# A change to a kernel

A Trainium2 kernel in raw Bass. Each change is traced through the code before it is run; then its result is given, and at the end why.

## The inputs

From the reference program:

~~~python
kernel_name = 'mk_adaln_d1_jaxref_r4_683526'
_drawn_inputs = setup_inputs
def setup_inputs(seed: int=0):
    np.random.seed(seed)
    _w = jnp.asarray
    def _L0_attn_setup():
        import jax, jax.numpy as jnp
        import numpy as np
        import math
        B, T, E = (1, 512, 256)
        H = 16
        D = E // H
        L = 64
        key = jax.random.key(seed)
        ks = jax.random.split(key, 7)
        s = lambda fan: 1.0 / math.sqrt(fan)
        return {'hidden_states': jax.random.normal(ks[0], (B, T, E), dtype=jnp.float32), 'Wq': jax.random.normal(ks[1], (E, E), dtype=jnp.float32) * s(E), 'Wk_down': jax.random.normal(ks[2], (L, E), dtype=jnp.float32) * s(E), 'Wv_down': jax.random.normal(ks[3], (L, E), dtype=jnp.float32) * s(E), 'q_to_latent': jax.random.normal(ks[4], (H, D, L), dtype=jnp.float32) * s(D), 'v_up': jax.random.normal(ks[5], (H, L, D), dtype=jnp.float32) * s(L), 'Wout': jax.random.normal(ks[6], (E, E), dtype=jnp.float32) * s(E)}
    _L0_attn_in = _L0_attn_setup()
    def _L0_ffn_setup():
        import jax, jax.numpy as jnp
        import numpy as np
        import math
        E = 16
        TOP_K = 2
        D = 256
        F = 1024
        SH = 512
        key = jax.random.key(seed)
        ks = jax.random.split(key, 10)
        s = lambda k, shape, fan: jax.random.normal(k, shape, jnp.float32) / np.sqrt(fan)
        return {'x': jax.random.normal(ks[0], (32, 64, D), jnp.float32), 'gate_w': s(ks[1], (E, D), D), 'up_w': s(ks[2], (E, F, D), D), 'up_b': s(ks[3], (E, F), D), 'gw': s(ks[4], (E, F, D), D), 'gb': s(ks[5], (E, F), D), 'down_w': s(ks[6], (E, D, F), F), 'down_b': s(ks[7], (E, D), F), 'sh_gate_w': s(ks[8], (SH, D), D), 'sh_up_w': s(ks[9], (SH, D), D), 'sh_down_w': s(jax.random.fold_in(key, 11), (D, SH), SH)}
    _L0_ffn_in = _L0_ffn_setup()
    _L0_c = _w((lambda *s: np.random.randn(*s).astype(np.float32) * 0.05)(8, 256))
    _L0_wmod = _w((lambda *s: np.random.randn(*s).astype(np.float32) * 0.05)(256, 6 * 256) * 256 ** (-0.5))
    _d = {'L0_attn_hidden_states': _L0_attn_in['hidden_states'], 'L0_attn_Wq': _L0_attn_in['Wq'], 'L0_attn_Wk_down': _L0_attn_in['Wk_down'], 'L0_attn_Wv_down': _L0_attn_in['Wv_down'], 'L0_attn_q_to_latent': _L0_attn_in['q_to_latent'], 'L0_attn_v_up': _L0_attn_in['v_up'], 'L0_attn_Wout': _L0_attn_in['Wout'], 'L0_ffn_gate_w': _L0_ffn_in['gate_w'], 'L0_ffn_up_w': _L0_ffn_in['up_w'], 'L0_ffn_up_b': _L0_ffn_in['up_b'], 'L0_ffn_gw': _L0_ffn_in['gw'], 'L0_ffn_gb': _L0_ffn_in['gb'], 'L0_ffn_down_w': _L0_ffn_in['down_w'], 'L0_ffn_down_b': _L0_ffn_in['down_b'], 'L0_ffn_sh_gate_w': _L0_ffn_in['sh_gate_w'], 'L0_ffn_sh_up_w': _L0_ffn_in['sh_up_w'], 'L0_ffn_sh_down_w': _L0_ffn_in['sh_down_w'], 'L0_c': _L0_c, 'L0_wmod': _L0_wmod}
    _x0 = _d['L0_attn_hidden_states']
    _d['L0_attn_hidden_states'] = jax.random.normal(jax.random.fold_in(jax.random.key(seed), 1), (8, 512, 256), dtype=_x0.dtype)
    del _x0
    return _d
def setup_inputs(seed=0):
    import zlib
    import numpy as np
    out = dict(_drawn_inputs(seed))
    spreads = {}
    factors = {'L0_ffn_up_b': 5.241, 'L0_ffn_gb': 5.091, 'L0_ffn_down_b': 6.25}
    for name, (base, spread) in spreads.items():
        noise = np.random.default_rng([zlib.crc32(name.encode()), seed]).standard_normal(out[name].shape)
        drawn = base * np.exp(spread * noise) if base else spread * noise
        out[name] = jnp.asarray(drawn.astype(out[name].dtype))
    for name, factor in factors.items():
        out[name] = (out[name] * factor).astype(out[name].dtype)
    return out
~~~

## The kernel

This version passes the check below. Parts that the changes do not touch are left out, as marked.

~~~python
from contextlib import ExitStack
import concourse.bass as bass
from concourse import mybir
ALU = mybir.AluOpType
ACT = mybir.ActivationFunctionType
F32 = mybir.dt.float32
F32R = mybir.dt.float32r
BF16 = mybir.dt.bfloat16
I32 = mybir.dt.int32
U32 = mybir.dt.uint32
NB = 8
T = 512
D = 256
NH = 16
DH = 16
NU = 16
NE = 16
F = 1024
SH = 512
# ... lines 20 to 23 left out
NP = 6
# ... lines 25 to 29 left out
BANK = {"sc": 0, "q0": 0, "k0": 1, "q1": 1, "k1": 0, "h2a": 0, "v0": 1, "v1": 1, "h2b": 0, "hTa": 0, "hTb": 0, "outa": 1,
        "outb": 0, "p0": 0, "p1": 1, "s2": 1, "h0": 1, "h1": 0, "s0": 1, "o0": 0, "o1": 1, "h2": 0, "h3": 1, "s1": 0}
ORDER = []
for _b in range(NB):
    for _m in range(4):
        ORDER.append(("glu", _b, _m))
# ... lines 36 to 42 stand in the diff
    def dram(name, shape, dt=F32):
        return nc.dram_tensor(name, shape, dt).ap()
    def at(name, addr, shape, dt=F32):
        return nc.alloc_sbuf_tensor_at(name, shape, dt, offset=addr)
    held = ExitStack()
    def sem(name):
        return held.enter_context(nc.semaphore(name))
    def kn(src):
        return src.rearrange("(k p) n -> p k n", p=128)
    LB = held.enter_context(nc.psum_tensor("LB", [128, 1536], F32))
    MB = held.enter_context(nc.psum_tensor("MB", [128, 1536], F32))
# ... lines 54 to 73 left out
    X = at("X", 29568, [128, 4, 4, D])
    HT = [at(f"HT{i}", 45952 + 2048 * i, [128, 512]) for i in range(2)]
    DN = [at(f"DN{i}", 50048 + 2048 * i, [128, 512]) for i in range(2)]
    D8 = [at(f"D8{i}", 54144 + 128 * i, [128, 32]) for i in range(2)]
    nf = at("nf", 54400, [128, 512])
    HNh = at("HNh", 56448, [128, 2, 512], F32R)
    HNl = at("HNl", 60544, [128, 2, 512], F32R)
    BT = [at(f"BT{i}", 64640 + 3072 * i, [128, 3, D]) for i in range(2)]
    tf = at("tf", 70784, [128, 2, D])
    th = at("th", 72832, [128, 4, D])
    H2 = at("H2", 76928, [128, 4, D])
    h2 = at("h2", 81024, [128, 2, 2, 512], F32R)
# ... lines 86 to 100 left out
    KS = at("KS", 167584, [128, 8, 512], F32R)
# ... lines 102 to 108 left out
    P = [at(f"P{i}", 194848 + 5120 * i, [128, 1280]) for i in range(NP)]
# ... lines 110 to 138 left out
    WG = [WG0, [at(f"WG1{p}", 91136 + 8192 * i, [128, 2, F], F32R) for i, p in enumerate("hl")]]
    WU = [WU0, [at(f"WU1{p}", 107520 + 8192 * i, [128, 2, F], F32R) for i, p in enumerate("hl")]]
    WR = [at("WR0", 123904, [128, 2048]), at("WR1", 140288, [128, 2048])]
    XT = [at("XT0", 132096, [128, 2, 2, 512], F32R), at("XT1", 148480, [128, 2, 2, 512], F32R)]
# ... lines 143 to 154 left out
    shG, shU = [w[:, :, 0:SH] for w in WG[1]], [w[:, :, 0:SH] for w in WU[1]]
# ... lines 156 to 159 left out
    c_us = [sem(f"c_us{i}") for i in range(2)]
    c_rd = [sem(f"c_rd{i}") for i in range(2)]
    c_hd = [sem(f"c_hd{i}") for i in range(2)]
    c_bt = [sem(f"c_bt{i}") for i in range(2)]
    c_gt, c_tab, c_h2d, c_xd = (sem(n) for n in ("c_gt", "c_tab", "c_h2d", "c_xd"))
# ... lines 165 to 169 left out
    (p_mod, p_fold, p_rows, p_hT, p_qk, p_v, p_mx, p_mt, p_mm, p_pv, p_out, p_h2T, p_sc) = (sem(n) for n in (
        "p_mod", "p_fold", "p_rows", "p_hT", "p_qk", "p_v", "p_mx", "p_mt", "p_mm", "p_pv", "p_out", "p_h2T", "p_sc"))
    p_gate, p_up, p_down, p_top, p_idx, p_turn = (sem(n) for n in ("p_gate", "p_up", "p_down", "p_top", "p_idx", "p_turn"))
    (a_s, a_rows, a_xh, a_hf, a_st, a_v, a_nm, a_p, a_us, a_hn, a_th, a_h2) = (sem(n) for n in (
        "a_s", "a_rows", "a_xh", "a_hf", "a_st", "a_v", "a_nm", "a_p", "a_us", "a_hn", "a_th", "a_h2"))
    a_sil, a_ht, a_cut, a_xt, a_score = (sem(n) for n in ("a_sil", "a_ht", "a_cut", "a_xt", "a_score"))
    (d_s, d_w, d_modT, d_mod, d_gate, d_mv1, d_hh, d_st, d_mx, d_nm, d_rec, d_tf, d_mv2, d_h2, d_lg) = (sem(n) for n in (
        "d_s", "d_w", "d_modT", "d_mod", "d_gate", "d_mv1", "d_hh", "d_st", "d_mx", "d_nm", "d_rec", "d_tf", "d_mv2",
        "d_h2", "d_lg"))
# ... lines 179 to 181 left out
    (g_ks, g_fill, g_rs1, g_P, g_nf, g_hn, g_x2, g_rs2, g_h2, g_ht) = (sem(n) for n in (
        "g_ks", "g_fill", "g_rs1", "g_P", "g_nf", "g_hn", "g_x2", "g_rs2", "g_h2", "g_ht"))
# ... lines 184 to 189 left out
    def n_glu(b, m):
        return 4 * b + m + 1
# ... lines 192 to 218 left out
    def sync_program(e):
# ... lines 220 to 226 left out
        def stack(u, half):
            base = 64 * (u % 2)
# ... lines 229 to 234 left out
            for kind, dst in ((0, QS), (1, KS)):
                src = ST[2 * (u % 2) + kind]
                for r, part in enumerate((0, 1, 0) if kind == 0 else (0, 0, 1)):
                    e.dma_start(dst[base + 16 * r:base + 16 * r + 16, hs, :].bitcast(F32),
                                src[64 * half:64 * half + 64, part, :].bitcast(F32)).then_inc(c_stack[2 * (u % 2) + half], 16)
        def take_heads(u, g):
            e.wait_ge(a_us, 2 * u + g + 1)
            if u >= 2:
                e.wait_ge(c_rd[u % 2], 16 * (u // 2))
                e.wait_ge(g_nf, u - 1)
            e.dma_start(D8[u % 2][64 * g:64 * g + 64, :], Us[g][1:128:32, :]).then_inc(c_us[g], 16)
            e.dma_start(HT[u % 2][64 * g:64 * g + 64, :], Us[g][0:128:2, :]).then_inc(c_us[g], 16)
        def inverses(u):
            e.wait_ge(d_rec, u + 1)
            e.dma_start(rdD[u].rearrange("h (c t) -> (h c) t", t=32), D8[u % 2][:]).then_inc(c_rd[u % 2], 16)
        def spread_inverses(u):
            e.wait_ge(c_rd[u % 2], 16 * (u // 2 + 1))
            if u >= 2:
                e.wait_ge(g_nf, u - 1)
            e.dma_start(DN[u % 2][:], rdD[u].unsqueeze(1).broadcast_to([8, DH, 512])).then_inc(c_hd[u % 2], 16)
        def store_x2(b):
            e.wait_ge(g_x2, 2 * b + 2)
            e.dma_start(xD[b], X[:, b % 4, :, :]).then_inc(c_xd, 16)
        def store_h2(b):
            e.wait_ge(g_h2, 2 * b + 2)
            e.dma_start(tabv[b][:, :, 0:D], H2[:]).then_inc(c_tab, 16)
            if b + 2 < NB:
                load_bt(b + 2)
        def store_split(b):
            e.wait_ge(d_h2, 2 * b + 2)
            e.dma_start(hD[b], h2[:].bitcast(F32)).then_inc(c_h2d, 16)
# ... lines 266 to 284 left out
        for u in range(NU):
            b, odd = u // 2, u % 2
            for k in range(8):
                if not odd:
                    if b >= 2 and k == 2:
                        store_x2(b - 2)
                    if b >= 2 and k == 5 and b + 2 < NB:
                        e.wait_ge(a_th, 2 * b - 2)
                        e.wait_ge(c_xd, 16 * (b - 1))
# ... lines 294 to 304 left out
                if k == 5 and u:
                    inverses(u - 1)
                if k == 4 and u + 2 < NU:
                    stack(u + 2, 0)
                if k == 6 and u:
                    spread_inverses(u - 1)
                if k == 5:
                    take_heads(u, 0)
                if k == 1 and u:
                    take_heads(u - 1, 1)
                if odd and b >= 2 and k == 4:
# ... lines 316 to 322 stand in the diff
                    e.dma_start(WR[0][:, 0:1024].rearrange("p (k n) -> p k n", k=2), kn(sg)).then_inc(c_wr[0], 16)
                    e.dma_start(WR[0][:, 1024:2048].rearrange("p (k n) -> p k n", k=2), kn(su)).then_inc(c_wr[0], 16)
                if (u, k) == (NU - 2, 7):
                    e.wait_ge(c_h2d, 16)
                    e.wait_ge(p_pv, 4 * (NB - 2) + 4)
                    e.dma_start(XT[0][:].bitcast(F32), hD[0]).then_inc(c_xt[0], 16)
        def load_xl(b):
            if b:
                e.wait_ge(d_eo, 4 * b)
            e.wait_ge(c_xd, 16 * (b + 1))
            e.dma_start(GBt[:], modD[b, 5:6, :].broadcast_to([128, D])).then_inc(c_gbt, 16)
            e.dma_start(XL[:], xD[b]).then_inc(c_xl, 16)
        def load_h(b):
            if b >= 2:
                e.wait_ge(p_up, n_glu(b - 2, 3))
            e.wait_ge(c_h2d, 16 * (b + 1))
            e.dma_start(XT[b % 2][:].bitcast(F32), hD[b]).then_inc(c_xt[b % 2], 16)
        def store_out(b):
            e.wait_ge(d_eo, 4 * b + 4)
            e.dma_start(outv[b], EO[:]).then_inc(c_out, 16)
            if b + 1 < NB:
# ... lines 344 to 352 stand in the diff
            if w == 0:
# ... lines 354 to 362 stand in the diff
                store_split(NB - 1)
            if kind == "glu" and i == 1 and b + 1 < NB:
                load_h(b + 1)
            if w == 12:
                e.wait_ge(d_top, 2)
                for k in range(4):
                    dst = tab.rearrange("(b k p) r -> k p b r", k=4, p=128)[k, :, :, D:D + NE]
                    e.dma_start(dst, PT[:, k * 128:(k + 1) * 128].rearrange("p (b e) -> p b e", e=NE)).then_inc(c_sco, 16)
            if w in range(14, 30, 2):
                load_gate_rows((w - 14) // 2)
            if w == 4:
                e.wait_ge(c_xd, 16 * (NB - 1))
                e.dma_start(VR[:], cpos[:, 512:520]).then_inc(c_pos, 16)
                e.dma_start(VB[:], cpos[:, 1024:1536]).then_inc(c_pos, 16)
            if w == W_PIECES:
                e.wait_ge(d_cut, n_cut(0))
                e.dma_start(WR[0][:].rearrange("p (k n) -> p k n", k=2), kn(gw[0])).then_inc(c_wr[0], 16)
                e.wait_ge(d_cut, n_cut(1))
# ... lines 381 to 387 left out
        def load_db(x_):
            if x_ >= 2:
                e.wait_ge(d_eo, n_edown(x_ - 2, 3))
            e.dma_start(DB[x_ % 2][:], db[x_:x_ + 1, :].broadcast_to([128, D])).then_inc(c_db[x_ % 2], 16)
# ... lines 392 to 399 left out
        e.wait_ge(c_tab, 16 * NB)
        e.wait_ge(c_out, 16 * NB)
    def tensor_program(e):
# ... lines 403 to 408 left out
        def terms3(ps, lh, ll, rh, rl, hook=None):
# ... lines 410 to 414 left out
        def hT(b, c, name):
            e.wait_ge(a_xh, 2 * b + 2)
            ps = spare(name)
# ... lines 418 to 421 left out
        def qk(b, c, kind, name):
            wh, wl = W["wk" if kind else "wq"]
            e.wait_ge(hl_done, 2 * b + 2)
            ps = spare(name)
# ... lines 426 to 434 left out
        def vproj(b, i, name):
            e.wait_ge(hl_done, 2 * b + 2)
            ps = spare(name)
            rows_by_weight(ps, hh, hl, *W["wv"], i).then_inc(p_v, 1)
            free[BANK[name]] = (a_v, 2 * b + i + 1)
        def outproj(b, i, name):
            e.wait_ge(g_hn, 2 * b + 2)
            ps = spare(name)
            rows_by_weight(ps, HNh, HNl, *W["wo"], i).then_inc(p_out, 1)
            free[BANK[name]] = (d_tf, 2 * b + i + 1)
        def h2T(b, c, name):
            e.wait_ge(g_h2, 2 * b + 2)
            ps = spare(name)
            for k in range(4):
                m = e.transpose(ps[:, k * 128:(k + 1) * 128], H2[:, k, c * 128:(c + 1) * 128], ident)
            m.then_inc(p_h2T, 1)
            free[BANK[name]] = (d_h2, 2 * b + c + 1)
        def scores(b, name):
            o = 112 - 16 * b
            e.wait_ge(d_h2, 2 * b + 2)
            ps = spare(name)
            terms3(ps[:], lambda k: GPh[:, k, o:o + 128], lambda k: GPl[:, k, o:o + 128],
                   lambda k: h2[:, 0, k, :], lambda k: h2[:, 1, k, :]).then_inc(p_sc, 1)
            free[BANK[name]] = (d_lg, b + 1)
        def maxima(u, k, pair=None):
            base, n = 64 * (u % 2), n_head(u, k)
            if k % 4 == 0:
                e.wait_ge(c_stack[2 * (u % 2) + k // 4], 96 * (u // 2 + 1))
            for j, i in enumerate((1, 2, 0, 3)):
                if n and j != 2:
                    e.wait_ge(d_mx, 3 * (n - 1) + (1, 2, None, 3)[j])
# ... lines 466 to 471 left out
                m = e.matmul(MB[:, o:o + w], QS[base:base + 48, k, i * 128:(i + 1) * 128],
                             KS[base:base + 48, k, 0:w], start=True, stop=True)
# ... lines 474 to 477 left out
        def put_max(u, half):
            e.wait_ge(d_mx, 3 * n_head(u, 4 * half + 3) + 3 + (1 if u + 1 < NU or half == 0 else 0))
            e.transpose(MB[0:16, 1280:1408], NM[:, half, :], ident).then_inc(p_mt, 1)
# ... lines 481 to 495 stand in the diff
                yield
        def pv(u, g, part):
            b, c = u // 2, u % 2
# ... lines 499 to 547 left out
        for u in range(NU):
            b, odd = u // 2, u % 2
            new, new2, old, old2 = b + 1 < NB, b + 2 < NB, 1 <= b, 2 <= b
            for k in range(8):
# ... lines 552 to 568 left out
                if not odd:
                    if k in (1, 2) and new:
                        qk(b + 1, 0, k - 1, ("q0", "k0")[k - 1])
                    if k == 3 and b >= 3:
                        scores(b - 3, "sc")
                    if k in (6, 7) and new:
                        qk(b + 1, 1, k - 6, ("q1", "k1")[k - 6])
                else:
                    if k == 1 and old2:
                        h2T(b - 2, 0, "h2a")
                    if k in (2, 3) and new:
                        vproj(b + 1, k - 2, f"v{k - 2}")
                    if k == 3 and old2:
# ... lines 582 to 591 stand in the diff
                e.wait_ge(d_top, 1)
                for k in range(4):
                    m = e.transpose(UB[:, k * 128:(k + 1) * 128], S[:, k * 128:(k + 1) * 128], ident)
                m.then_inc(p_top, 1)
            elif T_BIT <= t < T_SEL - 1:
                e.wait_ge(d_top, t + 1)
                e.matmul(XB[:, 0:1], Gm, cnt, start=True, stop=True).then_inc(p_top, 1)
            elif t == T_SEL:
# ... lines 600 to 602 left out
            elif t == T_TIE:
                e.wait_ge(d_top, t + 1)
                e.matmul(XB[:, 3:4], Lm, PT[:, 511:512], start=True, stop=True).then_inc(p_top, 1)
            elif t == T_POS:
# ... lines 607 to 609 left out
                m.then_inc(p_top, 1)
        def tick():
            ticks[0] += 1
            if ticks[0] > 0 and ticks[0] % 3 == 0:
# ... lines 614 to 619 stand in the diff
            cs = slice(128 * m, 128 * m + 128)
            if n >= 2:
                e.wait_ge(a_sil, n - 1)
            terms3(ps[:, 0:512], lambda k: wg[0][:, k, cs], lambda k: wg[1][:, k, cs], lambda k: xt[:, 0, k, :],
                   lambda k: xt[:, 1, k, :], hook).then_inc(p_gate, 1)
            hook()
            if n >= 2:
                e.wait_ge(d_hf, n - 1)
            terms3(ps[:, 512:1024], lambda k: wu[0][:, k, cs], lambda k: wu[1][:, k, cs], lambda k: xt[:, 0, k, :],
                   lambda k: xt[:, 1, k, :], hook).then_inc(p_up, 1)
            hook()
        def down(n, q, slots, g0, fs, piece=None):
            ps = (LB, MB)[q % 2][:, 1024:1280]
# ... lines 633 to 666 left out
        e.wait_ge(a_p, 2 * 8 * NU)
        e.wait_ge(d_cut, n_cut(0))
        ticks[0] = -1000
# ... lines 670 to 687 stand in the diff
            if w in (44, 45):
                turn(0, w - 44)
# ... lines 690 to 696 stand in the diff
                for q in (2 * i, 2 * i + 1):
                    slots = [4 * (b % 2) + j for j in range(4)]
                    down(n_down(b, q) - 1, q, slots, 4 * b, (0, 1))
                    tick()
                    down(n_down(b, q) - 1, q, slots, 4 * b, (2, 3))
                    tick()
# ... lines 703 to 720 left out
    def scalar_program(e):
# ... lines 722 to 754 left out
        def put_max(u, half):
            e.wait_ge(p_mt, 2 * u + half + 1)
            if u:
                e.wait_ge(d_nm, 2 * u + half - 1)
                e.wait_ge(c_nm[half], 32 * u)
            e.activation(NMh[half][:], MB[0:16, 1280:1408], ACT.Copy, scale=-1.0)
            e.activation(NMf[half][:], MB[0:16, 1280:1408], ACT.Copy, scale=-1.0).then_inc(a_nm, 1)
        def store_max(u, half):
            base = 64 * (u % 2)
            e.wait_ge(d_nm, 2 * u + half + 1)
            if u >= 2:
                e.wait_ge(p_mm, n_main(u - 2, 4 * half + 3))
            for r, part in enumerate((NMh, NMl)):
                e.dma_start(QS[base + 48 + r:base + 49 + r, 4 * half:4 * half + 4, :].rearrange(
                    "p h (i t) -> p (h i) t", t=128).bitcast(F32), part[half][:].bitcast(F32)).then_inc(c_nm[half], 16)
        def main(u, k):
            n = n_head(u, k)
# ... lines 772 to 780 stand in the diff
                e.wait_ge(c_us[g], 32 * u)
            e.activation(Us[g][:], UB[:], ACT.Copy).then_inc(a_us, 1)
        def split_heads(u):
            b, c = u // 2, u % 2
            e.wait_ge(g_nf, u + 1)
            if b:
                e.wait_ge(p_out, 2 * b)
            e.activation(HNh[:, c, :], nf[:], ACT.Copy).then_inc(a_hn, 1)
        def scale2(b, half):
            e.wait_ge(g_rs2, b + 1)
            if b:
                e.wait_ge(g_h2, 2 * b)
            for k in (2 * half, 2 * half + 1):
                m = e.activation(th[:, k, :], X[:, b % 4, k, :], ACT.Identity, bias=nm2[:, k:k + 1], scale=rs2[:, k:k + 1])
            m.then_inc(a_th, 1)
        def h2T(b, c, name):
            e.wait_ge(p_h2T, 2 * b + c + 1)
            if b:
                e.wait_ge(p_sc, b)
                e.wait_ge(c_h2d, 16 * b)
            e.activation(h2[:, 0, c, :], SPARE[BANK[name]][:], ACT.Copy).then_inc(a_h2, 1)
        def cut(p, j):
            (wh, _), rv, ks, cs = cut_of(p, j)
            e.wait_ge(c_wr[p % 2], n_piece(p))
            if p == 0:
                e.wait_ge(p_v, 2 * NB)
                e.wait_ge(c_stack[0], 96 * (NU // 2))
                e.wait_ge(c_stack[1], 96 * (NU // 2))
            elif p in (piece_g(0), piece_u(0)):
                e.wait_ge(p_sc, NB)
                e.wait_ge(c_xd, 16 * NB)
            elif p > 1 and p % 3 == 1:
                e.wait_ge(p_down, n_edown((p - 4) // 3, 0) - 1)
            elif p > 1:
                e.wait_ge(p_up, n_eglu((p - 2) // 3 - 2, 7))
            e.activation(wh[:, ks, cs], rv[:, ks, cs], ACT.Copy).then_inc(a_cut, 1)
        late = []
        def flush():
            if late:
# ... lines 820 to 823 left out
                if n == 0:
                    e.wait_ge(c_us[0], 32 * NU)
                    e.wait_ge(c_us[1], 32 * NU)
                e.activation(HTh[:, slot, :], HF[i][:], ACT.Copy).then_inc(a_ht, 1)
        def glu(n, m, bias, slot, hfree):
            i = m % 2
            e.wait_ge(p_gate, n + 1)
            if n >= 2:
                e.wait_ge(d_hf, n - 1)
            e.activation(SIL[i][:], (LB, MB)[i][:, 0:512], ACT.Silu, bias=bias).then_inc(a_sil, 1)
            flush()
            late.append((n, slot, i, hfree))
        def turn(x_, ck):
            e.wait_ge(p_turn, 2 * x_ + ck + 1)
            e.wait_ge(p_up, n_eglu(x_ - 2, 7) if x_ else n_glu(NB - 2, 3))
            e.activation(XT[x_ % 2][:, 0, ck, :], SPARE[ck][:], ACT.Copy).then_inc(a_xt, 1)
        e.wait_ge(c_ct, 32)
        e.activation(sT, cT, ACT.Exp, scale=-1.0).then_inc(a_s, 1)
# ... lines 842 to 850 left out
        e.activation(modS[:], LB[0:NB, :], ACT.Copy).then_inc(a_rows, 1)
# ... lines 852 to 860 left out
        for u in range(NU):
            b, odd = u // 2, u % 2
            new, new2, old, old2 = b + 1 < NB, b + 2 < NB, 1 <= b, 2 <= b
            for k in range(8):
# ... lines 865 to 877 left out
                if not odd:
# ... lines 879 to 884 left out
                    if k in (3, 4) and old2:
                        scale2(b - 2, k - 3)
                else:
                    if k == 1 and old2:
                        h2T(b - 2, 0, "h2a")
                    if k in (2, 3) and new:
                        vproj(b + 1, k - 2, f"v{k - 2}")
                    if k == 3 and old2:
                        h2T(b - 2, 1, "h2b")
                    if k == 3 and old:
                        split_heads(u - 2)
                    if k in (2, 4) and new2:
# ... lines 897 to 922 stand in the diff
                e.activation(S[:], LG[:], ACT.Exp, scale=-1.0).then_inc(a_score, 1)
            if w in (44, 45):
                turn(0, w - 44)
            if kind == "glu":
                glu(n_glu(b, i) - 1, i, 0.0, 4 * (b % 2) + i, n_down(b - 2, 3) if b >= 2 else 0)
            elif b == NB - 1 and i == 0:
                flush()
            if w >= W_PIECES:
                j = w - W_PIECES
                cut(piece_g(0) + j // 4, j % 4)
# ... lines 933 to 948 left out
    def vector_program(e):
        own = [0]
        def kept(m):
            m.then_inc(d_own, 1)
            own[0] += 1
        def settled():
            e.wait_ge(d_own, own[0])
# ... lines 956 to 959 left out
        def moments(stt, mvt, rst, nmt, done):
# ... lines 961 to 966 left out
            e.tensor_scalar(nmt[:], mvt[:, :, 0], -1.0, None, ALU.mult).then_inc(done, 1)
# ... lines 968 to 974 left out
        def split_weight(n, src):
# ... lines 976 to 981 left out
            e.tensor_tensor(l_, src, h_.bitcast(F32), ALU.subtract).then_inc(d_w, 1)
# ... lines 983 to 987 left out
        def qk(b, c, kind, name):
# ... lines 989 to 991 left out
            e.scalar_tensor_tensor(out=ST[sl][:, 1, :], in0=SPARE[BANK[name]][:], scalar=1.0 if kind else 0.125,
                                   in1=ST[sl][:, 0, :].bitcast(F32), op0=ALU.mult, op1=ALU.subtract).then_inc(d_st, 1)
        def maxima(u, k):
            n = n_head(u, k)
            for bank, blocks in ((2, (1,)), (1, (2, 0)), (0, (3,))):
# ... lines 997 to 1003 left out
                m.then_inc(d_mx, 1)
# ... lines 1005 to 1009 left out
        def inverses(u):
            e.wait_ge(c_us[0], 32 * (u + 1))
            e.wait_ge(c_us[1], 32 * (u + 1))
            e.reciprocal(D8[u % 2][:], D8[u % 2][:]).then_inc(d_rec, 1)
        def outproj(b, i, name):
            e.wait_ge(p_out, 2 * b + i + 1)
            e.wait_ge(c_bt[b % 2], 16 * (b // 2 + 1))
            if 2 * b + i:
                e.wait_ge(g_x2, 2 * b + i)
            e.tensor_tensor(tf[:], SPARE[BANK[name]][:].rearrange("p (k d) -> p k d", k=2),
                            BT[b % 2][:, 0:1, :].broadcast_to([128, 2, D]), ALU.mult).then_inc(d_tf, 1)
# ... lines 1021 to 1027 left out
        def h2T(b, c, name):
            e.wait_ge(a_h2, 2 * b + c + 1)
            e.tensor_tensor(h2[:, 1, c, :], SPARE[BANK[name]][:], h2[:, 0, c, :].bitcast(F32), ALU.subtract).then_inc(d_h2, 1)
        def scores(b, name):
            e.wait_ge(p_sc, b + 1)
            if b:
                e.wait_ge(d_lg, b)
            else:
                e.wait_ge(g_fill, 1)
            e.tensor_tensor(LG[:], LG[:], SPARE[BANK[name]][:], ALU.add).then_inc(d_lg, 1)
# ... lines 1038 to 1042 left out
        e.tensor_tensor(sT, sT, cT, ALU.mult).then_inc(d_s, 1)
# ... lines 1044 to 1048 left out
        e.tensor_scalar(modT[:, 1, :, :], modT[:, 1, :, :], 1.0, None, ALU.add).then_inc(d_modT, 1)
# ... lines 1050 to 1053 left out
        for c in range(2):
            hT(0, c)
            e.wait_ge(d_hh, c + 1)
            e.tensor_tensor(hl[:, c, :], hf[:, c, :], hh[:, c, :].bitcast(F32), ALU.subtract).then_inc(hl_done, 1)
# ... lines 1058 to 1069 left out
        for u in range(NU):
            b, odd = u // 2, u % 2
            new, new2, old, old2 = b + 1 < NB, b + 2 < NB, 1 <= b, 2 <= b
            for k in range(8):
# ... lines 1074 to 1097 left out
                else:
                    if k == 0 and new:
# ... lines 1100 to 1103 left out
                        moments1(b + 2)
                    if k == 2 and old2:
                        h2T(b - 2, 0, "h2a")
                    if k == 4 and old2:
# ... lines 1108 to 1114 stand in the diff
                    e.wait_ge(a_rows, 1)
                    kept(e.scalar_tensor_tensor(out=modA[:], in0=gates, scalar=-1.0, in1=gates, op0=ALU.mult, op1=ALU.max))
                    kept(e.tensor_scalar(modB[:], gates, 0.0, 2.0, ALU.is_ge, ALU.mult))
                    settled()
                    e.tensor_scalar(modA[:], modA[:], 0.25, None, ALU.max)
                    kept(e.tensor_scalar(modB[:], modB[:], -1.0, None, ALU.add))
                    settled()
                    e.tensor_tensor(gates, modA[:], modB[:], ALU.mult)
                    e.tensor_scalar(modS[:, 4 * D:5 * D], modS[:, 4 * D:5 * D], 1.0, None, ALU.add).then_inc(d_mod, 1)
                if (u, k) == (0, 4):
                    split_weight("wo", wor[:])
                    grv = gr.rearrange("p (k n) -> p k n", k=2)
                    e.wait_ge(g_fill, 1)
# ... lines 1128 to 1140 stand in the diff
                e.wait_ge(a_score, 1)
                kept(e.tensor_scalar(S[:], S[:], 1.0, None, ALU.add))
                settled()
                e.reciprocal(S[:], S[:])
                e.tensor_copy(iotab[:], iotaf)
                e.memset(cur, 1 << 29).then_inc(d_top, 1)
            elif t == 1:
                e.wait_ge(p_top, 1)
                e.tensor_copy(PT[:], UB[:]).then_inc(d_top, 1)
            elif t < T_SEL:
# ... lines 1151 to 1160 left out
                if n >= 0:
# ... lines 1162 to 1164 left out
                    e.tensor_scalar(jk[:], S[:], cur.bitcast(F32), None, ALU.is_ge, ALU.add, accum_out=cnt).then_inc(d_top, 1)
            elif t == T_SEL:
# ... lines 1167 to 1172 left out
                e.tensor_tensor_scan(PT[:], EQ[:], SC[:], 0.0, ALU.add, ALU.add).then_inc(d_top, 1)
            elif t == T_TIE:
# ... lines 1175 to 1184 left out
                e.tensor_tensor_scan(PT[:], GT[:], SC[:], 0.0, ALU.add, ALU.add).then_inc(d_top, 1)
            elif t == T_POS:
# ... lines 1187 to 1189 left out
                e.scalar_tensor_tensor(out=EQ[:], in0=PT[:], scalar=offs, in1=GT[:], op0=ALU.add, op1=ALU.mult).then_inc(d_top, 1)
            elif t == T_VAL:
# ... lines 1192 to 1201 left out
                e.scalar_tensor_tensor(out=R[:], in0=GT[:], scalar=-128.0, in1=PT[:], op0=ALU.mult, op1=ALU.add).then_inc(d_top, 1)
# ... lines 1203 to 1208 left out
            elif t < T_END:
                if t == T_HOT:
                    e.wait_ge(d_top, T_VAL + 1)
                    e.wait_ge(c_tab, 16 * NB)
                onehot(0, 2 * (t - T_HOT))
                onehot(0, 2 * (t - T_HOT) + 1)
        def tick():
# ... lines 1216 to 1218 left out
        def onehot(x_, part):
            ks = slice(8 * part, 8 * part + 8)
# ... lines 1221 to 1223 left out
            e.tensor_tensor(OH[:, ks, :], rv, iotab[:].unsqueeze(1).broadcast_to([128, 8, 128]), ALU.is_equal).then_inc(d_oh, 1)
        def index(x_):
# ... lines 1226 to 1232 left out
            e.scalar_tensor_tensor(out=IDX[x_ % 3][:], in0=sv[:, :, 1], scalar=128.0, in1=sv[:, :, 0], op0=ALU.mult,
                                   op1=ALU.add).then_inc(d_idx, 1)
        def turn(x_, ck):
            e.wait_ge(a_xt, 2 * x_ + ck + 1)
            e.tensor_tensor(XT[x_ % 2][:, 1, ck, :], SPARE[ck][:], XT[x_ % 2][:, 0, ck, :].bitcast(F32), ALU.subtract).then_inc(d_xt, 1)
        def glu(n, m, bias):
            i = m % 2
            e.wait_ge(p_up, n + 1)
            e.wait_ge(a_sil, n + 1)
            if n >= 2:
                e.wait_ge(g_ht, n - 1)
            e.scalar_tensor_tensor(out=HF[i][:], in0=(LB, MB)[i][:, 512:1024], scalar=bias, in1=SIL[i][:], op0=ALU.add,
# ... lines 1245 to 1277 stand in the diff
                index(0)
            if w in (44, 45):
                turn(0, w - 44)
            if kind == "glu":
                for _ in range(4):
                    tick()
                glu(n_glu(b, i) - 1, i, 0.0)
            else:
                for q in (2 * i, 2 * i + 1):
                    tick()
# ... lines 1288 to 1291 left out
                    e.tensor_tensor(tb[q % 2][:], (LB, MB)[q % 2][:, 1024:1280], GBt[:], ALU.mult).then_inc(d_tb, 1)
# ... lines 1293 to 1296 left out
                    e.tensor_tensor(EO[:, q, :], tb[q % 2][:], XL[:, q, :], ALU.add).then_inc(d_eo, 1)
# ... lines 1298 to 1304 left out
        for x_ in range(NE):
# ... lines 1306 to 1318 left out
            for q in range(4):
# ... lines 1320 to 1322 left out
                e.tensor_tensor(tb[q % 2][:], (LB, MB)[q % 2][:, 1024:1280], DB[x_ % 2][:], ALU.add).then_inc(d_tb, 1)
# ... lines 1324 to 1329 left out
                e.scalar_tensor_tensor(out=EO[:, q, :], in0=tb[q % 2][:], scalar=xg[:, q, D + x_:D + x_ + 1],
                                       in1=xg[:, q, D + NE:ROW], op0=ALU.mult, op1=ALU.mult).then_inc(d_eo, 1)
                if nxt:
                    cut(e, piece_u(x_ + 1), q)
    def cut(e, p, j):
        (wh, wl), rv, ks, cs = cut_of(p, j)
        e.wait_ge(a_cut, n_cut(p, j))
        e.tensor_tensor(wl[:, ks, cs], rv[:, ks, cs], wh[:, ks, cs].bitcast(F32), ALU.subtract).then_inc(d_cut, 1)
    def pool_program(e):
        own = [0]
        def kept(m):
            m.then_inc(g_own, 1)
            own[0] += 1
        def settled():
            e.wait_ge(g_own, own[0])
        def moments(b, ready, rst, nmt, done):
# ... lines 1346 to 1348 left out
            e.tensor_tensor(nmt[:], nmt[:], rst[:], ALU.mult).then_inc(done, 1)
        def hT(b, c):
            e.wait_ge(d_hh, 2 * b + c + 1)
            e.tensor_tensor(hl[:, c, :], hf[:, c, :], hh[:, c, :].bitcast(F32), ALU.subtract).then_inc(hl_done, 1)
        def main(u, k):
            n = n_head(u, k)
            e.wait_ge(a_p, 2 * n + 2)
# ... lines 1356 to 1361 left out
        def normalise(u):
            e.wait_ge(c_us[0], 32 * (u + 1))
            e.wait_ge(c_us[1], 32 * (u + 1))
            e.wait_ge(c_hd[u % 2], 16 * (u // 2 + 1))
            if u:
                e.wait_ge(g_hn, u)
            e.tensor_tensor(nf[:], HT[u % 2][:], DN[u % 2][:], ALU.mult).then_inc(g_nf, 1)
        def split_heads(u):
            e.wait_ge(a_hn, u + 1)
            e.tensor_tensor(HNl[:, u % 2, :], nf[:], HNh[:, u % 2, :].bitcast(F32), ALU.subtract).then_inc(g_hn, 1)
        def outproj(b, i):
            xs = X[:, b % 4, 2 * i:2 * i + 2, :]
            e.wait_ge(d_tf, 2 * b + i + 1)
            e.tensor_tensor(xs, xs, tf[:], ALU.add).then_inc(g_x2, 1)
        def shift2(b, half):
            ks = slice(2 * half, 2 * half + 2)
            e.wait_ge(a_th, 2 * b + half + 1)
            if b:
                e.wait_ge(p_h2T, 2 * b)
                e.wait_ge(c_tab, 16 * b)
            e.wait_ge(c_bt[b % 2], 16 * (b // 2 + 1))
            kept(e.tensor_tensor(th[:, ks, :], th[:, ks, :], BT[b % 2][:, 2:3, :].broadcast_to([128, 2, D]), ALU.mult))
            settled()
            e.tensor_tensor(H2[:, ks, :], th[:, ks, :], BT[b % 2][:, 1:2, :].broadcast_to([128, 2, D]), ALU.add).then_inc(g_h2, 1)
# ... lines 1386 to 1391 left out
        e.memset(KS[96:128, :, :].bitcast(F32), 1.0).then_inc(g_ks, 1)
# ... lines 1393 to 1401 left out
        for u in range(NU):
            b, odd = u // 2, u % 2
            new2, old, old2 = b + 2 < NB, 1 <= b, 2 <= b
            for k in range(8):
                main(u, k)
                if not odd:
# ... lines 1408 to 1415 left out
                    if k == 3 and old:
                        split_heads(u - 2)
                    if k in (4, 6) and old2:
                        shift2(b - 2, k // 6)
                else:
                    if k == 0 and old:
                        normalise(u - 2)
                    if k == 1 and new2:
# ... lines 1424 to 1438 stand in the diff
            if hfree:
                e.wait_ge(p_down, hfree)
            e.tensor_tensor(HTl[:, slot, :], HF[i][:], HTh[:, slot, :].bitcast(F32), ALU.subtract).then_inc(g_ht, 1)
        def index(x_):
            e.wait_ge(d_idx, x_ + 1)
            if x_ >= 2:
                e.wait_ge(d_eo, n_edown(x_ - 2, 3))
            for q in range(4):
                e.indirect_dma_start(out=XG[x_ % 2][:, q, :], out_offset=None, in_=tab,
# ... lines 1448 to 1465 stand in the diff
                e.wait_ge(c_tab, 16 * NB)
                index(0)
            n = n_glu(b, i) - 1
            if kind == "glu" and n:
                pb, pm = (n - 1) // 4, (n - 1) % 4
                glu(n - 1, pm, 4 * (pb % 2) + pm, n_down(pb - 2, 3) if pb >= 2 else 0)
            elif kind == "down" and b == NB - 1 and i == 0:
                glu(4 * NB - 1, 3, 4 * (b % 2) + 3, n_down(b - 2, 3))
        e.wait_ge(c_out, 16 * NB)
        for x_ in range(NE):
# ... lines 1476 to 1483 left out
            for q in range(4):
                e.wait_ge(d_eo, n_edown(x_, q))
                e.indirect_dma_start(out=out2, out_offset=bass.IndirectOffsetOnAxis(ap=IDX[x_ % 3][:, q:q + 1], axis=0),
                                     in_=EO[:, q, :], in_offset=None, compute_op=ALU.add).then_inc(c_scat, 16)
# ... lines 1488 to 1549 left out
~~~

## The check

Each version is built for the chip and then run in the instruction-level simulator with its race detector on. The run must end, and the outputs must be finite and agree with the reference within bounds. A version can fail by a data race, a semaphore race, a deadlock, NaN or inf, wrong values, a read of memory that it has not written, or a refusal by the build. The simulator fills memory that was never written with NaN and refuses most reads of bytes that still belong to an earlier tile.

## Change 1, to the kernel above

~~~diff
--- before.py
+++ after.py
@@ -36,7 +36,7 @@
         if _b and _m < 2:
             ORDER.append(("down", _b - 1, _m))
 ORDER += [("down", NB - 1, 0), ("down", NB - 1, 1)]
-W_TOPK = 10
+W_TOPK = 7
 W_PIECES = 42
 def block_program(nc, x, wq, wkd, wvd, q2l, vup, wo, gate, uw, ub, gw, gb, dw, db, sg, su, sd, ct, wmod,
                   cst, cpos, out):
@@ -316,7 +316,7 @@
                     store_split(b - 2)
                 if k == 7 and u + 2 < NU:
                     stack(u + 2, 1)
-                if (u, k) == (NU - 2, 5):
+                if (u, k) == (NU - 2, 1):
                     e.wait_ge(p_v, 2 * NB)
                     for i in range(4):
                         e.wait_ge(c_stack[i], 96 * (NU // 2))
@@ -344,9 +344,9 @@
                 load_xl(b + 1)
         take_heads(NU - 1, 1)
         inverses(NU - 1)
+        spread_inverses(NU - 1)
         e.wait_ge(p_pv, 2 * NU)
         e.dma_start(WR[1][:, 0:1024].rearrange("p (k n) -> p k n", k=4), kn(sd)).then_inc(c_wr[1], 16)
-        spread_inverses(NU - 1)
         e.wait_ge(a_p, 2 * 8 * NU)
         load_xl(0)
         for w, (kind, b, i) in enumerate(ORDER):
@@ -354,9 +354,9 @@
                 store_x2(NB - 2)
             if w == 3:
                 store_h2(NB - 2)
-            if w == 5:
+            if w == 4:
+                store_x2(NB - 1)
                 store_split(NB - 2)
-                store_x2(NB - 1)
             if w == 6:
                 store_h2(NB - 1)
             if w == W_TOPK:
@@ -481,15 +481,20 @@
             free["mb2"] = (a_nm, 2 * u + half + 1)
         def main(u, k):
             base, n = 64 * (u % 2), n_head(u, k)
+            last = u == NU - 1
+            ps = MB if last and k % 2 else LB
+            if last and k == 1:
+                e.wait_ge(d_mx, 3 * 8 * NU)
+                e.wait_ge(a_nm, 2 * NU)
             if k % 4 == 0:
                 e.wait_ge(c_nm[k // 4], 32 * (u + 1))
             for j in (2, 1, 3, 0):
                 if n == 0:
                     e.wait_ge(a_rows, 1)
-                elif j in (2, 0):
-                    e.wait_ge(a_p, 2 * (n - 1) + (2 if j == 0 else 1))
+                elif j in (2, 0) and not (last and k == 1):
+                    e.wait_ge(a_p, 2 * (n - (2 if last and k else 1)) + (2 if j == 0 else 1))
                 o, w = SPAN[j]
-                m = e.matmul(LB[:, o:o + w], KS[base:base + 50, k, j * 128:(j + 1) * 128],
+                m = e.matmul(ps[:, o:o + w], KS[base:base + 50, k, j * 128:(j + 1) * 128],
                              QS[base:base + 50, k, 128 * j:512], start=True, stop=True)
                 if j in (3, 0):
                     m.then_inc(p_mm, 1)
@@ -582,10 +587,12 @@
                         h2T(b - 2, 1, "h2b")
                     if k in (5, 6) and new2:
                         hT(b + 2, k - 5, ("hTa", "hTb")[k - 5])
-                    if k in (6, 7) and old:
+                    if k in (6, 7) and old and new:
                         outproj(b - 1, k - 6, ("outa", "outb")[k - 6])
         pv(NU - 1, 1, 0)
         pv(NU - 1, 1, 1)
+        outproj(NB - 2, 0, "o0")
+        outproj(NB - 2, 1, "o1")
         ticks = [0]
         def topk_step(t):
             if t == 0:
@@ -614,6 +621,11 @@
                 topk_step(ticks[0] // 3 - 1)
         def no_tick():
             pass
+        parts = [0]
+        def last_scores():
+            parts[0] += 1
+            if parts[0] == 2:
+                scores(NB - 1, "s0")
         def glu(n, m, wg, wu, xt, hook):
             i = m % 2
             ps = (LB, MB)[i]
@@ -670,18 +682,17 @@
         for w, (kind, b, i) in enumerate(ORDER):
             if w == 1:
                 scores(NB - 3, "s2")
-            if w == 4:
+            if w == 3:
                 outproj(NB - 1, 0, "o0")
                 outproj(NB - 1, 1, "o1")
+                h2T(NB - 2, 0, "h1")
+                h2T(NB - 2, 1, "h0")
             if w == 5:
-                h2T(NB - 2, 0, "h0")
-                h2T(NB - 2, 1, "h1")
-                scores(NB - 2, "s0")
-            if w == 9:
-                h2T(NB - 1, 0, "h2")
-                h2T(NB - 1, 1, "h3")
+                scores(NB - 2, "s1")
+            if w == 6:
+                h2T(NB - 1, 0, "h0")
+                h2T(NB - 1, 1, "h1")
             if w == W_TOPK:
-                scores(NB - 1, "s1")
                 ticks[0] = -5
             if w == W_PIECES:
                 index(0)
@@ -690,7 +701,7 @@
             if kind == "glu":
                 if i == 0:
                     e.wait_ge(c_xt[b % 2], 16 * (b // 2 + 1))
-                glu(n_glu(b, i) - 1, i, shG, shU, XT[b % 2], tick)
+                glu(n_glu(b, i) - 1, i, shG, shU, XT[b % 2], last_scores if w == 6 else tick)
             else:
                 if b == 0 and i == 0:
                     e.wait_ge(d_cut, n_cut(1))
@@ -772,9 +783,10 @@
             e.wait_ge(p_mm, 2 * n + 1)
             if n >= NP:
                 e.wait_ge(p_pv, (n - NP) // 4 + 1)
-            e.activation(P[n % NP][:, 512:1280], LB[:, 512:1280], ACT.Exp).then_inc(a_p, 1)
+            ps = MB if u == NU - 1 and k % 2 else LB
+            e.activation(P[n % NP][:, 512:1280], ps[:, 512:1280], ACT.Exp).then_inc(a_p, 1)
             e.wait_ge(p_mm, 2 * n + 2)
-            e.activation(P[n % NP][:, 0:512], LB[:, 0:512], ACT.Exp).then_inc(a_p, 1)
+            e.activation(P[n % NP][:, 0:512], ps[:, 0:512], ACT.Exp).then_inc(a_p, 1)
         def store_heads(u, g):
             e.wait_ge(p_pv, 2 * u + g + 1)
             if u:
@@ -897,26 +909,26 @@
                         scale1(b + 2, k // 4)
                     if k in (5, 6) and new2:
                         hT(b + 2, k - 5, ("hTa", "hTb")[k - 5])
-                if u == NU - 1 and 2 <= k < 6:
-                    cut(0, k - 2)
+                if u == NU - 2 and 3 <= k < 7:
+                    cut(0, k - 3)
         store_heads(NU - 1, 1)
         split_heads(NU - 2)
-        scale2(NB - 2, 0)
-        scale2(NB - 2, 1)
         for w, (kind, b, i) in enumerate(ORDER):
-            if w == 3:
+            if w == 2:
+                split_heads(NU - 1)
+                scale2(NB - 2, 0)
+                scale2(NB - 2, 1)
                 cut(1, 0)
                 cut(1, 1)
-                split_heads(NU - 1)
-            if w == 5:
-                h2T(NB - 2, 0, "h0")
-                h2T(NB - 2, 1, "h1")
-            if w == 6:
+            if w == 3:
+                h2T(NB - 2, 0, "h1")
+                h2T(NB - 2, 1, "h0")
+            if w == 4:
                 scale2(NB - 1, 0)
                 scale2(NB - 1, 1)
-            if w == 9:
-                h2T(NB - 1, 0, "h2")
-                h2T(NB - 1, 1, "h3")
+            if w == 6:
+                h2T(NB - 1, 0, "h0")
+                h2T(NB - 1, 1, "h1")
             if w == W_TOPK:
                 e.wait_ge(d_lg, NB)
                 e.wait_ge(c_xd, 16 * NB)
@@ -1108,7 +1120,7 @@
                         h2T(b - 2, 1, "h2b")
                     if k in (6, 7) and new2:
                         hT(b + 2, k - 6)
-                    if k == 7 and old:
+                    if k == 7 and old and new:
                         outproj(b - 1, 0, "outa")
                 if (u, k) == (0, 2):
                     gates = modS[:].rearrange("p (a r d) -> p a r d", a=2, r=3)[:, :, 2, :]
@@ -1128,13 +1140,37 @@
                     kept(e.tensor_copy(GPh[:, :, 112:128], grv))
                     settled()
                     e.tensor_tensor(GPl[:, :, 112:128], grv, GPh[:, :, 112:128].bitcast(F32), ALU.subtract).then_inc(d_gate, 1)
-                if u == NU - 1 and 2 <= k < 6:
-                    cut(e, 0, k - 2)
-        outproj(NB - 2, 1, "outb")
+                if u == NU - 2 and 3 <= k < 7:
+                    cut(e, 0, k - 3)
+        def add_x(b, i):
+            xs = X[:, b % 4, 2 * i:2 * i + 2, :]
+            e.wait_ge(d_tf, 2 * b + i + 1)
+            e.tensor_tensor(xs, xs, tf[:], ALU.add).then_inc(g_x2, 1)
+        def normalise(u):
+            e.wait_ge(c_us[0], 32 * (u + 1))
+            e.wait_ge(c_us[1], 32 * (u + 1))
+            e.wait_ge(c_hd[u % 2], 16 * (u // 2 + 1))
+            e.wait_ge(g_hn, u)
+            e.tensor_tensor(nf[:], HT[u % 2][:], DN[u % 2][:], ALU.mult).then_inc(g_nf, 1)
+        def split_heads(u):
+            e.wait_ge(a_hn, u + 1)
+            e.tensor_tensor(HNl[:, u % 2, :], nf[:], HNh[:, u % 2, :].bitcast(F32), ALU.subtract).then_inc(g_hn, 1)
+        def shift2(b, half):
+            ks = slice(2 * half, 2 * half + 2)
+            e.wait_ge(a_th, 2 * b + half + 1)
+            e.wait_ge(p_h2T, 2 * b)
+            e.wait_ge(c_tab, 16 * b)
+            kept(e.tensor_tensor(th[:, ks, :], th[:, ks, :], BT[b % 2][:, 2:3, :].broadcast_to([128, 2, D]), ALU.mult))
+            settled()
+            e.tensor_tensor(H2[:, ks, :], th[:, ks, :], BT[b % 2][:, 1:2, :].broadcast_to([128, 2, D]), ALU.add).then_inc(g_h2, 1)
+        outproj(NB - 2, 0, "o0")
+        add_x(NB - 2, 0)
+        outproj(NB - 2, 1, "o1")
+        inverses(NU - 1)
+        add_x(NB - 2, 1)
         stats2(NB - 2, 0)
         stats2(NB - 2, 1)
         moments2(NB - 2)
-        inverses(NU - 1)
         ticks = [-1000]
         def topk_step(t):
             if t == 0:
@@ -1245,33 +1281,31 @@
                                    op1=ALU.mult).then_inc(d_hf, 1)
         for w, (kind, b, i) in enumerate(ORDER):
             if w == 1:
+                normalise(NU - 1)
+                split_heads(NU - 1)
                 scores(NB - 3, "s2")
-            if w == 3:
+            if w == 2:
+                shift2(NB - 2, 0)
                 cut(e, 1, 0)
                 cut(e, 1, 1)
-            if w == 4:
-                outproj(NB - 1, 0, "o0")
-                outproj(NB - 1, 1, "o1")
+            if w == 3:
+                for j in range(2):
+                    outproj(NB - 1, j, f"o{j}")
+                    add_x(NB - 1, j)
                 stats2(NB - 1, 0)
-            if w == 5:
-                h2T(NB - 2, 0, "h0")
-                h2T(NB - 2, 1, "h1")
-                scores(NB - 2, "s0")
                 stats2(NB - 1, 1)
                 moments2(NB - 1)
+                h2T(NB - 2, 0, "h1")
+                h2T(NB - 2, 1, "h0")
+            if w == 5:
+                shift2(NB - 1, 0)
+                shift2(NB - 1, 1)
+                scores(NB - 2, "s1")
             if w == 6:
-                e.wait_ge(a_th, 2 * NB - 1)
-                e.wait_ge(p_h2T, 2 * NB - 2)
-                e.wait_ge(c_tab, 16 * (NB - 1))
-                kept(e.tensor_tensor(th[:, 0:2, :], th[:, 0:2, :], BT[1][:, 2:3, :].broadcast_to([128, 2, D]), ALU.mult))
-                settled()
-                e.tensor_tensor(H2[:, 0:2, :], th[:, 0:2, :], BT[1][:, 1:2, :].broadcast_to([128, 2, D]),
-                                ALU.add).then_inc(g_h2, 1)
-            if w == 9:
-                h2T(NB - 1, 0, "h2")
-                h2T(NB - 1, 1, "h3")
+                h2T(NB - 1, 0, "h0")
+                h2T(NB - 1, 1, "h1")
+                scores(NB - 1, "s0")
             if w == W_TOPK:
-                scores(NB - 1, "s1")
                 ticks[0] = -5
                 topk_step(0)
             if w == W_PIECES:
@@ -1424,15 +1458,13 @@
                         moments(b + 2, d_mv1, rs, nm1, g_rs1)
                     if k == 4 and old:
                         split_heads(u - 2)
-                    if k == 7 and old:
+                    if k == 7 and old and b + 1 < NB:
                         outproj(b - 1, 0)
                     if k == 7 and new2:
                         hT(b + 2, 0)
-        outproj(NB - 2, 1)
         normalise(NU - 2)
         split_heads(NU - 2)
         moments(NB - 2, d_mv2, rs2, nm2, g_rs2)
-        shift2(NB - 2, 0)
         def glu(n, m, slot, hfree):
             i = m % 2
             e.wait_ge(a_ht, n + 1)
@@ -1448,18 +1480,10 @@
                                      in_offset=bass.IndirectOffsetOnAxis(ap=IDX[x_ % 3][:, q:q + 1], axis=0)
                                      ).then_inc(c_xg[x_ % 2], 16)
         for w, (kind, b, i) in enumerate(ORDER):
-            if w == 0:
+            if w == 2:
                 shift2(NB - 2, 1)
             if w == 3:
-                normalise(NU - 1)
-                split_heads(NU - 1)
-            if w == 4:
-                outproj(NB - 1, 0)
-                outproj(NB - 1, 1)
-            if w == 5:
                 moments(NB - 1, d_mv2, rs2, nm2, g_rs2)
-            if w == 6:
-                shift2(NB - 1, 1)
             if w == W_PIECES:
                 e.wait_ge(c_sco, 64)
                 e.wait_ge(c_gt, 16 * NB)
~~~

### Trace

1. Hunks in order.
   - `W_TOPK` goes from 10 to 7.
   - Sync: the WR[0] load moves from (14,5) to (14,1). `spread_inverses(15)` moves ahead of the p_pv wait. `store_x2(7)` and `store_split(6)` go to w 4 (semaphores c_xd, c_h2d).
   - Tensor: in unit 15, odd k of `main` uses MB. `outproj(6)` moves after the last pv. `outproj(7)`, `h2T(6)`, `h2T(7)` and the scores move, with new bank names, and `last_scores` is a hook.
   - Scalar: the exp reads MB. `cut(0)` moves to unit 14, k 3..6. `split_heads(15)`, `scale2` and `h2T` move.
   - Vector: it gains `add_x`, `normalise`, `split_heads` and `shift2` (X, nf, HNl, H2; g_x2, g_nf, g_hn, g_h2).
   - Pool: it loses the matching work.

2. ORDER by hand: w0..3 are glu 0,0..3; w4 is glu 1,0; w5 is down 0,0; w6 is glu 1,1; w7 is down 0,1; w8 and w9 are glu 1,2 and 1,3. `last_scores` at w 6 therefore meets a glu, and `W_TOPK` 7 is a down.

3. Does MB in unit 15 collide with the maxima? At k=1 the tensor queue waits `d_mx >= 384` and `a_nm >= 32`, which covers every maximum read and both NM reads in bank 2. At k=2, n=122, the wait is a_p 241 or 242, the two exps of head 120 from LB. At k=3, n=123, it is 243 or 244, those of head 121 from MB. At k=7 it is 251 or 252. The alternation holds, and the `a_p >= 256` wait stands before the shared glu. Where `put_max(15,1)` is issued on the tensor queue is left out, so no cycle is claimed.

4. WR[0] load at (14,1): `p_v >= 16` comes from `vproj(7)` at u=13, k 2 and 3. Each c_stack at 768 needs `stack(15,0)` at (13,4) and `stack(15,1)` at (13,7), both already issued. The scalar `cut(0,0)` at the end of (14,3) waits on c_wr[0], so the queue must reach (14,1) first. There `take_heads(13,1)` needs a_us 28. `main(14,2)`, n=114, already needs p_pv 28, so that head group is computed by then; the exact scalar line of `store_heads(13,1)` is left out. The cut itself waits only c_stack[0] and c_stack[1], but the load it waits for was issued after all four. Closed on the printed waits.

5. `outproj(6)`: the tensor wait is g_hn 14, given by pool `split_heads(13)` at (15,4). Vector `outproj(6,0)` waits p_out 13 and g_x2 12, then `add_x` waits d_tf 13 and raises g_x2 to 13. `outproj(6,1)` waits 13 before it rewrites tf, and `add_x(6,1)` gives 14. The pool and vector guards `old and new` agree, and both old trailing calls are gone, so nothing is added twice.

6. nf and HNl now have writers on two engines. Pool `normalise(14)` gives g_nf 15 and pool `split_heads(14)` gives g_hn 15. Vector `normalise(15)` waits `g_hn >= 15` before touching nf, and c_hd[1] 128 for DN[1]. Sync issues `spread_inverses(15)` after c_rd[1] 128 and g_nf 14. Vector `inverses(15)` precedes `normalise(15)`, so the DMA chain is not waiting on itself. Scalar `split_heads(15)` at w 2 needs g_nf 16 and p_out 14, both reachable, while vector waits for a_hn 16 at w 1. Scalar w 0 and w 1 need only p_gate and d_hf 1. No cycle.

7. H2 and th for batch 6: vector `shift2(6,0)` and pool `shift2(6,1)` write disjoint halves. g_h2 is only awaited at 14, their sum. For batch 7 vector does both halves after a_th 15 and 16, p_h2T 14 and c_tab 112; `store_h2(6)` is issued at w 3. BT[1] was awaited by vector in `outproj(7)`. Ordered.

8. Spare banks at w 3: o0 is bank 0, o1 bank 1, h1 bank 0 after d_tf 15, h0 bank 1 after d_tf 16. At w 5, s1 is bank 0. At w 6, h0 is bank 1 and h1 bank 0, and then s0 is bank 1 after d_h2 16. Vector runs `h2T(7)` before its scores and glu, and scalar `h2T(7)` needs p_sc 7 and c_h2d 112, from `store_split(6)` at w 4. The hook's scores meet their waits before the rest of that glu.

9. Now the moved stores and everything that waits on c_xd. `store_x2(b)` adds 16. Sync issues `store_x2(5)` at (14,2) and `store_x2(6)` at w 0. Before the change `store_x2(7)` was at w 5. Further down the same loop body stands:
   `if w == 4: e.wait_ge(c_xd, 16 * (NB - 1))`
   then the loads of VR and VB. There 112 was exactly the sum of all seven stores issued, so every one had landed.

10. After the change, w 4 first runs `store_x2(NB - 1)`, which waits g_x2 16 and starts the eighth store, and then reaches `wait_ge(c_xd, 112)`. The issued total is now 128. With the first six stores done c_xd is 96; eight increments from store 6 and eight from store 7 also make 112. Is store 6 known to be finished before store 7 is issued?
   - `g_x2 >= 16` tells of arithmetic on X only.
   - `store_h2(6)` at w 3 waits g_h2 14, which follows from reads of X, not from the DMA.
   - `load_xl(0)` waits only c_xd 16.
   - The scalar queue's c_xd 128 wait comes at w 7.
   No printed line observes 112 before store 7 starts.

11. Could queue order save it? Under "DMA: Bandwidth & Descriptors" the Trainium skill says completion is not FIFO per issuing engine, and that two in-flight DMAs sharing a semaphore can fill each other's count before the earlier one has landed. HWDGE also posts any unused share of 16 at once. So the wait can be met by increments of store 7 while store 6 still reads X. `VR` and `VB` have hidden addresses; if they lie over a part of X that an unfinished store still reads, the same gap may be a data race as well, but the ambiguous wait is there without that.

12. c_h2d for contrast: each scalar `h2T(b)` waits 16*b before the next split is stored, so only one such store is in flight. `store_split(6)` at w 4 keeps that discipline.

13. Ranking: bank alternation, shared-engine counters and the tail order close. The w 4 wait on c_xd stays open: 112 is awaited with 128 issued, and different increments can meet it on any schedule order in the code. The forecast is a semaphore race reported at that wait, with a data race on X as the lesser alternative.

Verdict before the run: it fails with a semaphore race (chance of passing: 14 in 100).

### Result

The version failed with a semaphore race.

~~~text
SemaphoreRace: SP (I-766) waits for semaphore $127 c_xd >= 112, which can be met by SP (I-756) (incremented it to 112) and also by SP (I-762) (incremented it to 128): on hardware the wait may pass after either.
~~~

## Trying a fix

Steps 9 to 11 found this fault. I-766 is the w 4 wait for c_xd >= 112; I-756 is store 6, reaching 112, and I-762 the moved `store_x2(NB - 1)`, reaching 128. Store 7 must be issued only once store 6 is counted.

~~~diff
--- before.py
+++ after.py
@@ -356,4 +356,5 @@
                 store_h2(NB - 2)
             if w == 4:
+                e.wait_ge(c_xd, 16 * (NB - 1))
                 store_x2(NB - 1)
                 store_split(NB - 2)
~~~

The new wait counts all seven stores issued so far, and store 7 follows it in the SP queue, so its increments come after those counted at 112. The older w 4 wait then has only one way to be met, and later `load_xl` waits regain the former order. The wait needs only store 6, issued at w 0, so no cycle is added. The remaining risk is a second fault in the moved tail or in left-out aliases, which the first message could have hidden. Chance of passing: 83 in 100.

The patched version passed the check.

The run confirms that one wait for 112 ahead of store 7 closes the race, and no second fault showed; the patched version was not run on a chip. It cures the fault. Given up: store 7 can no longer overlap store 6, and `store_split(NB - 2)` queues behind the wait. The forecast's "needs only store 6" is false: 112 counts all seven stores, six of them issued before w 0.

## Why change 1 failed

The deciding rule is the Trainium skill's, from its DMA page: two DMAs in flight on one semaphore can fill each other's count. In the earlier kernel store 7 came at w 5, behind the wait, so 112 was the sum of everything issued. A chip's wait could pass early.

The trace in hindsight. The trace's forecast was right, and by the real cause. Step 10 decided it. The result settles its doubt about an unseen ordering line, since the checker found none.

Step 6 is false in "need only p_gate and d_hf 1": the flush for n == 0 also waits `c_us[0]` and `c_us[1]` at 32 * 16 = 512. `take_heads(15, 0)` at (15,5) brings `c_us[0]` to 512, and the tail `take_heads(NU - 1, 1)` brings `c_us[1]` there. Printed `glu` has no d_hf wait for n < 2, so that 1 rests on left-out lines.

Step 4 is false in "waits only c_stack[0] and c_stack[1]": the cut also waits `p_v` at 16. It is also false that each `c_stack` at 768 needs `stack(15,0)` and `stack(15,1)`: these bring `c_stack[2]` and `c_stack[3]` there, while `c_stack[0]` and `c_stack[1]` get there by `stack(14,0)` at (12,4) and `stack(14,1)` at (12,7). That step also leans on a left-out `store_heads` line.

Step 1 is false where it says that `outproj(7)` and the scores move with new bank names: `outproj(7)` keeps `o0` and `o1`, and `scores(6)` stays at w 5.

Whether the failing version also had the data race on X of step 11 stays open, as the addresses of `VR` and `VB` are hidden. In the patched version the first seven stores have landed before the loads of `VR` and `VB`, as before the change.

To carry over. When a DMA start is moved ahead of a wait on the same semaphore, recount what is issued by then: a threshold below that sum can be ambiguous unless the transfers that it counts were known to have landed before any transfer beyond them was started.
